# A change to a kernel

A Trainium2 kernel in raw Bass. Each change is traced through the code before it is run; then its result is given, and at the end why.

## The inputs

From the reference program:

~~~python
kernel_name = 'mk_vit_tower_d2_tok_img1024_r4_205bd2'
~~~

The reference program's inputs, by name, type and shape:

~~~text
x: float32 [16, 3, 96, 96]
L0_tok_W_lin: float32 [256, 768]
L0_tok_b_lin: float32 [256]
L0_tok_class_token: float32 [1, 1, 256]
L0_tok_position_embeddings: float32 [1, 37, 256]
L0_attn_Wq: float32 [256, 256]
L0_attn_Wk: float32 [256, 256]
L0_attn_Wv: float32 [256, 256]
L0_attn_Wo: float32 [256, 256]
L0_ffn_w_freq_real: float32 [256, 256]
L0_ffn_w_freq_imag: float32 [256, 256]
L0_ffn_bias: float32 [256]
L1_attn_in_proj_w: float32 [1024, 256]
L1_attn_conv_w: float32 [512, 64, 4]
L1_attn_conv_b: float32 [512]
L1_attn_ln_g: float32 [512]
L1_attn_ln_b: float32 [512]
L1_attn_fc_w: float32 [256, 512]
L1_attn_fc_b: float32 [256]
L1_attn_cproj_w: float32 [512, 256]
L1_attn_cproj_b: float32 [512]
L1_attn_out_w: float32 [256, 512]
L1_ffn_Wr: float32 [256, 16]
L1_ffn_br: float32 [16]
L1_ffn_W1: float32 [16, 256, 1024]
L1_ffn_b1: float32 [16, 1024]
L1_ffn_W2: float32 [16, 1024, 256]
L1_ffn_b2: float32 [16, 256]
~~~

## The kernel

This version passes the check below. Parts that the changes do not touch are left out, as marked.

~~~python
import numpy as np
import concourse.bass as bass
from concourse import mybir
from contextlib import ExitStack
F32 = mybir.dt.float32
BF16 = mybir.dt.bfloat16
I32 = mybir.dt.int32
ALU = mybir.AluOpType
ACT = mybir.ActivationFunctionType
AX = mybir.AxisListType
P = 128
IMAGES = 16
SEQ = 37
TOKENS = IMAGES * SEQ
HALF = TOKENS // 2
D = 256
DB = D // P
PATCH = 768
PB = PATCH // P
HEADS = 16
HD = D // HEADS
HPB = HEADS // DB
INNER = 512
IB = INNER // P
TAPS = 4
PADSEQ = SEQ + TAPS - 1
EPS = 1e-5
EXPERTS = 16
HIDDEN = 1024
HB = HIDDEN // P
PAIRS = 2 * TOKENS
TILES = EXPERTS + (PAIRS - EXPERTS) // P
AHEAD = 2
SLOTS = (TILES + AHEAD + 1) * P
ROWS = [P, P, P, P, TOKENS - 4 * P]
RT = len(ROWS)
LIMITS = (TOKENS - 1) // P + 1
WCOLS = DB * HIDDEN + HB * D + HB
RING = 4
ATT = [(h * HALF + o, n) for h in range(2) for o, n in ((0, 111), (111, 111), (222, 74))]
UNITS = [(t, b) for t in range(len(ATT)) for b in range(4)]
AW = 111
PAIRW = 3 * HD
CONST = {}
def _columns():
    at = 0
    for name, n in (("cos", SEQ), ("sin", SEQ), ("headmask", HPB), ("ident", P), ("means", P), ("ones", P),
                    ("tri", P), ("attmask", AW), ("tri16", EXPERTS + 1), ("slots16", RT * EXPERTS),
                    ("limits", LIMITS), ("iota16", EXPERTS)):
        CONST[name] = (at, n)
        at += n
    return at
NCONST = _columns()
VEC = {}
def _vcolumns():
    at = 0
    for name, n in (("ffn_bias", DB), ("conv_b", IB), ("ln_g", IB), ("ln_b", IB), ("fc_b", DB),
                    ("cproj_b", IB)):
        VEC[name] = (at, n)
        at += n
    return at
NVEC = _vcolumns()
def _jobs():
    def each(name, h, blocks):
        return [(name, h, m) for m in range(blocks)]
    v = [("spec_a", part, j) for part in range(2) for j in range(DB)]
    v += [("mean", 0, 0), ("mean", 0, 1)] + [("spec_m", d) for d in range(DB)]
    v += [(x, h, m, r) for h in range(2) for m in range(DB) for x in ("q", "k") for r in range(2)]
    v += [("fc_bias",)] + [("score", u) for u in range(len(UNITS))]
    v += each("wo", 0, DB) + [("mean", 1, 0)] + each("ffn", 0, DB)
    v += [("wo", 1, 0), ("mean", 2, 0), ("wo", 1, 1), ("mean", 1, 1)] + each("inh", 0, IB)
    v += each("ffn", 1, DB) + [("mean", 2, 1)] + each("inh", 1, IB)
    v += each("conv", 0, IB) + [("conv", 1, 0), ("mean", 3, 0)] + each("conv", 1, IB)[1:]
    v += each("fc", 0, DB) + [("mean", 3, 1)] + each("cproj", 0, IB)
    v += [("fc", 1, 0)] + each("out", 0, DB) + [("fc", 1, 1), ("mean", 4, 0)]
    v += each("cproj", 1, IB) + each("out", 1, DB) + [("mean", 4, 1)]
    v += [("logits",), ("count",), ("slots",), ("starts",), ("gt", 0), ("gt", 1)]
    v += [("b2", t) for t in range(RT)]
    a = each("tok", 0, DB) + each("tok", 1, DB) + [("var", 0, 0), ("var", 0, 1)]
    a += [("v", t) for t in range(len(ATT))]
    a += [("pt", u) for u in range(len(UNITS))]
    a += [("var", 1, 0), ("var", 2, 0), ("var", 1, 1)] + each("gate", 0, IB)
    a += [("var", 2, 1)] + each("gate", 1, IB) + [("var", 3, 0), ("var", 3, 1), ("var", 4, 0)]
    a += [("hrow", t) for t in range(RT - 1)] + [("var", 4, 1), ("hrow", RT - 1)]
    a += [("xrow", t) for t in range(RT)]
    return v, a
NORMS = [(0, 0), (0, 1), (1, 0), (2, 0), (1, 1), (2, 1), (3, 0), (3, 1), (4, 0), (4, 1)]
NORMALISED = [(0, 0), (0, 1), (2, 0), (2, 1), (4, 0), (4, 1)]
VJOBS, AJOBS = _jobs()
VNUM = {k: n for n, k in enumerate(VJOBS)}
ANUM = {k: n for n, k in enumerate(AJOBS)}
VBANKS = ABANKS = 3
def vit_tower_kernel(nc, patches, spec_w, spec_c, tok_w, tok_add, tok_sel, attn_w, consts, vecs,
                     inproj_w, conv_w, fc_w, cproj_w, out_w, router_w, router_b, experts, b2,
                     out):
    ctx = ExitStack()
    with ctx:
        def sb(name, shape, dt=F32):
            return ctx.enter_context(nc.sbuf_tensor(name, shape, dt))
        def sem(name):
            return ctx.enter_context(nc.semaphore(name))
        slot_rows = nc.dram_tensor("slot_rows", [SLOTS, D], F32).ap()
        cst = sb("cst", [P, NCONST])
        vec = sb("vec", [P, NVEC])
# ... lines 105 to 108 left out
        parts, at = [], 0
# ... lines 110 to 112 left out
        tokw, inw, convw, fcw, cprojw = parts
# ... lines 114 to 120 left out
        routerw = sb("routerw", [P, DB, EXPERTS])
        routerb = sb("routerb", [1, EXPERTS])
# ... lines 123 to 126 left out
        sc = patchm[0:AW, 0:8 * AW].rearrange("p (x n) -> p x n", x=2)
        pr = patchm[0:AW, 8 * AW:24 * AW].rearrange("p (x n) -> p x n", x=4)
        prT = patchm[0:AW, 24 * AW:32 * AW].rearrange("p (x n) -> p x n", x=2)
        res = patchm[:, 0:IB * TOKENS].rearrange("p (k n) -> p k n", k=IB)
        base = patchm[:, 0:RT * D].rearrange("p (t c) -> p t c", t=RT)
        xrow = patchm[:, RT * D:2 * RT * D].rearrange("p (t c) -> p t c", t=RT)
        vals = spec[0:AW, 0:len(ATT) * HEADS // 2 * PAIRW].rearrange("p (t a n) -> p t a n", t=len(ATT), n=PAIRW)
        gate = spec[:, 0:IB * TOKENS].rearrange("p (k n) -> p k n", k=IB)
        got = spec[:, 0:RT * D].rearrange("p (t c) -> p t c", t=RT)
        got2 = spec[:, RT * D:2 * RT * D].rearrange("p (t c) -> p t c", t=RT)
        keym = sb("keym", [P, 2 * IB * HALF])
        sq = keym[:, :].rearrange("p (h k n) -> p h k n", h=2, k=IB)
        kheads = wexp[:, 1:4, :].rearrange("p u c -> p (u c)")[:, 0:HEADS * TOKENS].rearrange(
            "p (m e n) -> p m e n", m=DB, e=HPB)
        hid = keym[:, 0:HB * P].rearrange("p (m n) -> p m n", m=HB)
        hpad = attnm[:, 0:IB * IMAGES * PADSEQ].rearrange("p (k i s) -> p k i s", k=IB, i=IMAGES)
        hT = sb("hT", [P, DB, TOKENS])
        xn = sb("xn", [P, DB, TOKENS])
        fcs = xn
        cen = sb("cen", [P, IB, TOKENS])
        qT = cen[:, 0:2, :]
        oT = cen[:, 2:4, :]
        std = sb("std", [P, 2, HALF])
        rstd = sb("rstd", [P, 2, HALF])
        fcb = sb("fcb", [P, DB])
        eps = sb("eps", [P, 1])
        spa = sb("spa", [P, 2, DB, D])
        specm = sb("specm", [P, DB, D])
        kr = sb("kr", [P, DB, HALF])
        rot1 = sb("rot1", [P, HALF])
        rot2 = sb("rot2", [P, HALF])
        identb = sb("identb", [P, P], BF16)
        maskb = sb("maskb", [AW, 4, AW], BF16)
        trib = sb("trib", [P, P], BF16)
# ... lines 161 to 164 left out
        psums = sb("psums", [AW, 2, 4])
        rden = sb("rden", [AW, 2, 4])
        prob = sb("prob", [P, RT, EXPERTS])
        rtmp = sb("rtmp", [P, RT, EXPERTS])
        pick = sb("pick", [P, 2, RT, EXPERTS])
        both = sb("both", [P, RT, EXPERTS], BF16)
        ptmp = sb("ptmp", [P, 2, RT, EXPERTS])
        gates = sb("gates", [P, RT, EXPERTS])
        slotv = sb("slotv", [P, RT, EXPERTS])
        red = sb("red", [P, 5, RT])
# ... lines 175 to 181 left out
        zeros = ysb[:, :]
        def c(name, rows=P):
            at, n = CONST[name]
            return cst[0:rows, at:at + n]
        def vcol(name, m):
            at, _ = VEC[name]
            return vec[:, at + m:at + m + 1]
        bank = [ctx.enter_context(nc.psum_tensor(f"bank{i}", [P, 512], F32)) for i in range(8)]
        vbank, abank, obank = bank[0:3], bank[3:6], bank[6:8]
        xs_bank, up_bank_a, up_bank_b, y_bank = bank[2], bank[3], bank[0], bank[6]
        def vb(key):
            return vbank[VNUM[key] % VBANKS]
        def ab(key):
            return abank[ANUM[key] % ABANKS]
        const_in, spec_in, tok_in, attn_in, rest_in = (
            sem(n) for n in ("const_in", "spec_in", "tok_in", "attn_in", "rest_in"))
        v_full, v_read = sem("v_full"), sem("v_read")
        a_full, a_read = sem("a_full"), sem("a_read")
        squared = sem("squared")
        xn_ready = sem("xn_ready")
# ... lines 202 to 206 left out
        zeros_ready = sem("zeros_ready")
        bf16_consts = sem("bf16_consts")
        q_ready = sem("q_ready")
        probs_ready = sem("probs_ready")
        sums_ready = sem("sums_ready")
        probs_normal = sem("probs_normal")
        pv_done = sem("pv_done")
        o_ready = sem("o_ready")
        dve_step = sem("dve_step")
        fc_folded = sem("fc_folded")
        fc_divided = sem("fc_divided")
        fc_ready = sem("fc_ready")
        shifted = sem("shifted")
        exped = sem("exped")
        picked = sem("picked")
        slots_ready = sem("slots_ready")
        scattered = sem("scattered")
        w_in = [sem(f"w_in{i}") for i in range(RING)]
        xs_first = [sem(f"xs_first{i}") for i in range(AHEAD)]
# ... lines 226 to 238 left out
        def tiles_of(eng, e):
            return (eng.value_load(starts[0:1, bass.ds(e, 1)], min_val=0, max_val=TILES - 1),
                    eng.value_load(starts[0:1, bass.ds(e + 1, 1)], min_val=1, max_val=TILES))
# ... lines 242 to 272 left out
            def expert(e, u, following):
                first, end = tiles_of(sp, e)
                with sp.Fori(first, end) as j:
                    sp.wait_ge(xs_turned, j + (AHEAD + 1))
                    sp.dma_start(xs[:, AHEAD, :], slot_rows[bass.ds((j + (AHEAD + 1)) * P, P), :]).then_inc(xs_in, 16)
                    sp.wait_ge(y_ready, j + 1)
                    sp.dma_start(slot_rows[bass.ds(j * P, P), :], ysb[:, :]).then_inc(y_out, 16)
                if following is not None:
                    sp.dma_start(wexp[:, u, :], experts[bass.ds(following, 1)].rearrange("o p c -> (o p) c")
                                 ).then_inc(w_in[u], 16)
                return end
# ... lines 284 to 333 left out
        def _(pe):
            order = {"v": 0, "a": 0}
            def fill(key):
                if key in VNUM:
                    n = VNUM[key]
                    assert n == order["v"], (key, n, order)
                    order["v"] += 1
                    if n >= VBANKS:
                        pe.wait_ge(v_read, n - VBANKS + 1)
                    return vb(key)
                n = ANUM[key]
                assert n == order["a"], (key, n, order)
                order["a"] += 1
                if n >= ABANKS:
                    pe.wait_ge(a_read, n - ABANKS + 1)
                return ab(key)
            def linear(key, dst, lhs, rhs, more=None):
                pairs = list(zip(lhs, rhs)) + (more or [])
                for k, (l, r) in enumerate(pairs):
                    mm = nc.tensor.matmul(dst, l, r, start=k == 0, stop=k == len(pairs) - 1)
                mm.then_inc(v_full if key in VNUM else a_full, 1)
            def cols(h):
                return slice(h * HALF, (h + 1) * HALF)
            ident, means = c("ident"), c("means")
            def mean(n, h, src, blocks):
                linear(("mean", n, h), fill(("mean", n, h))[:, 0:HALF], [means] * blocks,
                       [src[:, k, cols(h)] for k in range(blocks)])
            def var(n, h, blocks):
                b = fill(("var", n, h))
                pe.wait_ge(squared, NORMS.index((n, h)) + 1)
                linear(("var", n, h), b[:, 0:HALF], [means] * blocks, [sq[:, h, k, :] for k in range(blocks)])
            def read_out(*key):
                if key in VNUM:
                    pe.wait_ge(v_read, VNUM[key] + 1)
                else:
                    pe.wait_ge(a_read, ANUM[key] + 1)
            def dense(name, h, blocks, w, src, depth, first=0):
                for m in blocks:
                    linear((name, h, m), fill((name, h, m))[:, 0:HALF],
                           [w[:, k, first + m * P:first + (m + 1) * P] for k in range(depth)],
                           [src[:, k, cols(h)] for k in range(depth)])
# ... lines 375 to 385 left out
            def spec_m(d):
                b = fill(("spec_m", d))
                ds = slice(d * P, (d + 1) * P)
                linear(("spec_m", d), b[:, 0:D],
                       [spa[:, part, k, ds] for part in range(2) for k in range(DB)],
                       [f[:, k, :] for f in (co, ns) for k in range(DB)])
            pe.wait_ge(tok_in, 64)
            def tok(h, m):
                b = fill(("tok", h, m))
                ms = slice(m * P, (m + 1) * P)
                linear(("tok", h, m), b[:, 0:HALF], [tokw[:, k, ms] for k in range(PB)],
                       [xpatch[:, k, cols(h)] for k in range(PB)],
                       [(tokadd[:, ms], toksel[:, :])])
# ... lines 399 to 413 left out
            for h in range(2):
                pe.wait_ge(xn_ready, h + 1)
                for m in range(DB):
                    ms = slice(m * P, (m + 1) * P)
# ... lines 418 to 424 left out
                    c0, n = ATT[t]
                    linear(("v", t), fill(("v", t))[0:n, 0:D], [xn[:, k, c0:c0 + n] for k in range(DB)],
                           [attnw[:, 4, k, :] for k in range(DB)])
            pe.wait_ge(rest_in, 9 * 16)
            b = fill(("fc_bias",))
            for m in range(DB):
                for k in range(IB):
                    mm = nc.tensor.matmul(b[:, m:m + 1], fcw[:, k, m * P:(m + 1) * P], vcol("ln_b", k),
                                          start=k == 0, stop=k == IB - 1)
            mm.then_inc(v_full, 1)
            pe.wait_ge(bf16_consts, 2)
            for u in range(len(UNITS) + 4):
                if u < len(UNITS):
                    t, four = UNITS[u]
                    c0, n = ATT[t]
                    if four == 0 and t in (0, 3):
                        pe.wait_ge(k_split, 2 + 2 * (t // 3))
                        pe.wait_ge(q_ready, 2 + 2 * (t // 3))
                    b = fill(("score", u))
# ... lines 444 to 446 left out
                    nc.tensor.matmul(b[0:n, 0:4 * n].rearrange("p (a q) -> p a q", a=4), qT[:, m, c0:c0 + n],
                                     kheads[:, m, e:e + 4, c0:c0 + n],
                                     start=False, stop=True).then_inc(v_full, 1)
                if 0 <= u - 3 < len(UNITS):
                    w = u - 3
# ... lines 452 to 454 left out
                    for a in range(4):
                        mm = nc.tensor.transpose(b[0:n, a * n:(a + 1) * n], pr[0:n, w % 4, a * n:(a + 1) * n],
                                                 ident[0:n, 0:n])
                    mm.then_inc(a_full, 1)
                if 0 <= u - 4 < len(UNITS):
                    w = u - 4
                    t, four = UNITS[w]
                    n = ATT[t][1]
                    pe.wait_ge(a_read, ANUM["pt", w] + 1)
                    if four == 0 and t >= 2:
                        pe.wait_ge(o_ready, t - 1)
# ... lines 466 to 500 left out
            dense("inh", 1, range(IB), inw, cen, DB)
            pe.wait_ge(xn_ready, NORMALISED.index((2, 1)) + 1)
            dense("gate", 1, range(IB), inw, xn, DB, INNER)
            def conv(h, m):
                read_out("inh", h, m)
                linear(("conv", h, m), fill(("conv", h, m))[:, 0:HALF].rearrange("p (i s) -> p i s", s=SEQ),
                       [convw[:, m, tap, :] for tap in range(TAPS)],
                       [hpad[:, m, 8 * h:8 * h + 8, tap:tap + SEQ] for tap in range(TAPS)])
# ... lines 509 to 523 left out
            var(3, 1, IB)
            dense("cproj", 0, [3], cprojw, fcs, DB)
            dense("fc", 1, [0], fcw, cen, IB)
            read_out("cproj", 0, 3)
            dense("out", 0, range(DB), outw, cen, IB)
            dense("fc", 1, [1], fcw, cen, IB)
            read_out("out", 0, 1)
            mean(4, 0, hT, DB)
            pe.wait_ge(fc_ready, 2 * DB)
            dense("cproj", 1, [0, 1], cprojw, fcs, DB)
            var(4, 0, DB)
            dense("cproj", 1, [2, 3], cprojw, fcs, DB)
            def rows(name, src, t):
                b = fill((name, t))
                for m in range(DB):
                    mm = nc.tensor.transpose(b[0:ROWS[t], m * P:(m + 1) * P],
                                             src[:, m, t * P:t * P + ROWS[t]], ident)
                mm.then_inc(a_full, 1)
            read_out("cproj", 1, 3)
            rows("hrow", hT, 0)
            dense("out", 1, range(DB), outw, cen, IB)
            rows("hrow", hT, 1)
            read_out("out", 1, 1)
            mean(4, 1, hT, DB)
            rows("hrow", hT, 2)
            rows("hrow", hT, 3)
            var(4, 1, DB)
            rows("hrow", hT, 4)
            rows("xrow", xn, 0)
            rows("xrow", xn, 1)
            b = fill(("logits",))
            for t in range(RT):
                if t == HALF // P:
                    pe.wait_ge(xn_ready, len(NORMALISED))
                ts = slice(t * P, t * P + ROWS[t])
                es = slice(t * EXPERTS, (t + 1) * EXPERTS)
                if ROWS[t] < P:
                    nc.tensor.matmul(b[:, es], c("ones", 1), routerb[:, :], start=True, stop=True)
                nc.tensor.matmul(b[0:ROWS[t], es], c("ones", 1)[:, 0:ROWS[t]], routerb[:, :], start=True, stop=False)
                for k in range(DB):
                    mm = nc.tensor.matmul(b[0:ROWS[t], es], xn[:, k, ts], routerw[:, k, :],
                                          start=False, stop=k == DB - 1)
            mm.then_inc(v_full, 1)
            for t in range(2, RT):
                rows("xrow", xn, t)
            pe.wait_ge(picked, 1)
            b = fill(("count",))
            for t in range(RT):
                mm = nc.tensor.matmul(b[0:EXPERTS, 0:1], both[0:ROWS[t], t, :], onesb[0:ROWS[t], 0:1],
                                      start=t == 0, stop=t == RT - 1)
            mm.then_inc(v_full, 1)
            b = fill(("slots",))[:, 0:RT * EXPERTS]
            nc.tensor.matmul(b, trib[:, :], both[:, :, :].rearrange("p t e -> p (t e)"), start=True, stop=False)
            for t in range(RT - 1):
# ... lines 578 to 581 left out
            for k in range(LIMITS):
                mm = nc.tensor.matmul(b, over[:, k, :], slots16b[:, :], start=False, stop=k == LIMITS - 1)
            mm.then_inc(v_full, 1)
            linear(("starts",), fill(("starts",))[:, 0:EXPERTS + 1], [over[:, k, :] for k in range(LIMITS)],
                   [tri16b[:, :]] * LIMITS)
            pe.wait_ge(picked, 3)
            for g in range(2):
                b = fill(("gt", g))
                for t in ((0, 1, 2, 3), (4,))[g]:
                    mm = nc.tensor.transpose(b[0:EXPERTS, (t % 4) * P:(t % 4 + 1) * P], gates[:, t, :], ident)
                mm.then_inc(v_full, 1)
            for t in range(RT):
                b = fill(("b2", t))
                pe.wait_ge(v_read, VNUM["gt", t // 4] + 1)
                linear(("b2", t), b[0:ROWS[t], 0:D], [gT[:, t * P:t * P + ROWS[t]]], [b2s[:, :]])
            pe.wait_ge(v_read, len(VJOBS))
            pe.wait_ge(a_read, len(AJOBS))
            def turn(rows, j):
                for k in range(DB):
                    mm = nc.tensor.transpose(xs_bank[:, k * P:(k + 1) * P], rows[:, k * P:(k + 1) * P], ident)
                mm.then_inc(xs_turned, 1)
            for j in range(AHEAD):
                pe.wait_ge(xs_first[j], 16)
# ... lines 605 to 608 left out
            with pe.Fori(0, EXPERTS // RING) as g:
                for u in range(RING):
# ... lines 611 to 613 left out
                    with pe.Fori(first, end) as j:
                        pe.wait_ge(w_in[u], g * 16 + 16)
                        pe.wait_ge(xs_copied, j + 1)
                        for up_bank, full, m0 in ((up_bank_a, up_a, 0), (up_bank_b, up_b, 4)):
                            for i in range(4):
                                m = m0 + i
                                for k in range(DB):
                                    mm = nc.tensor.matmul(
                                        up_bank[:, i * P:(i + 1) * P], w1[:, k, m * P:(m + 1) * P],
                                        xsT[:, bass.ds(j, 1), k, :].rearrange("p j n -> p (j n)"),
                                        start=k == 0, stop=k == DB - 1)
                            mm.then_inc(full, 1)
                        pe.wait_ge(xs_in, j * 16 + 16)
                        pe.wait_ge(xs_copied, j + AHEAD)
                        turn(xs[:, AHEAD, :], j)
                        pe.wait_ge(relu_a, j + 1)
                        for m in range(HB):
                            if m == HB // 2:
                                pe.wait_ge(relu_b, j + 1)
                            mm = nc.tensor.matmul(y_bank[:, 0:D], hid[:, m, :], w2[:, m, :],
                                                  start=m == 0, stop=m == HB - 1)
                        mm.then_inc(down, 1)
        @block.scalar
        def _(act):
            def take(key):
                act.wait_ge(a_full, ANUM[key] + 1)
                return ab(key)
            def cols(h):
                return slice(h * HALF, (h + 1) * HALF)
            def square(n, h, blocks):
                act.wait_ge(v_read, VNUM["mean", n, h] + 1)
                nc.scalar.activation(sq[:, h, 0:blocks, :], cen[:, 0:blocks, cols(h)], ACT.Square
                                     ).then_inc(squared, 1)
            def deviation(n, h, blocks):
                nc.scalar.activation(std[:, h, :], take(("var", n, h))[:, 0:HALF], ACT.Sqrt, bias=eps[:, :],
                                     scale=D / (blocks * P)).then_inc(a_read, 1)
            def gates_of(h):
                for m in range(IB):
                    nc.scalar.activation(gate[:, m, cols(h)], take(("gate", h, m))[:, 0:HALF], ACT.Silu
                                         ).then_inc(a_read, 1)
            def fc_of(h):
                for m in range(DB):
                    act.wait_ge(fc_divided, DB * h + m + 1)
                    nc.scalar.activation(fcs[:, m, cols(h)], (rot1, rot2)[m][:, :], ACT.Silu,
                                         bias=fcb[:, m:m + 1]).then_inc(fc_ready, 1)
            def rows(name, dst, t):
                nc.scalar.activation(dst[0:ROWS[t], t, :], take((name, t))[0:ROWS[t], 0:D], ACT.Copy
                                     ).then_inc(a_read, 1)
            for h in range(2):
                for m in range(DB):
                    b = take(("tok", h, m))
                    nc.scalar.activation(hT[:, m, cols(h)], b[:, 0:HALF], ACT.Copy).then_inc(a_read, 1)
            act.wait_ge(eps_ready, 1)
            square(0, 0, DB)
            deviation(0, 0, DB)
            square(0, 1, DB)
            deviation(0, 1, DB)
            act.wait_ge(const_in, 16)
            def split_keys(h, m, heads):
                act.wait_ge(k_rotated, 2 * h + m + 1)
                for e in heads:
                    kk = nc.scalar.activation(kheads[:, m, e, cols(h)], kr[:, m, :], ACT.Copy,
                                              scale=c("headmask")[:, e:e + 1])
                if e == HPB - 1:
                    kk.then_inc(k_split, 1)
            for m in range(DB):
                split_keys(0, m, range(HPB))
            act.wait_ge(vals_zero, 1)
            for t, (c0, n) in enumerate(ATT):
                b = take(("v", t))
                values = b[0:n, 0:D].rearrange("p (a x d) -> p a x d", x=2, d=HD)
                nc.scalar.activation(vals[0:n, t, :, 0:HD], values[:, :, 0, :], ACT.Copy)
                nc.scalar.activation(vals[0:n, t, :, 2 * HD:3 * HD], values[:, :, 1, :], ACT.Copy).then_inc(a_read, 1)
            for u in range(len(UNITS) + 4):
                if u < len(UNITS):
                    n = ATT[UNITS[u][0]][1]
                    act.wait_ge(v_read, VNUM["score", u] + 1)
                    if u >= 4:
                        act.wait_ge(a_full, ANUM["pt", u - 4] + 1)
                    nc.scalar.activation(pr[0:n, u % 4, 0:4 * n], sc[0:n, u % 2, 0:4 * n], ACT.Exp,
                                         scale=HD ** -0.5).then_inc(probs_ready, 1)
                if 0 <= u - 3 < len(UNITS):
                    w = u - 3
                    n = ATT[UNITS[w][0]][1]
                    b = take(("pt", w))
                    if w >= 2:
                        act.wait_ge(pv_done, w - 1)
                    nc.scalar.activation(prT[0:n, w % 2, 0:4 * n], b[0:n, 0:4 * n], ACT.Copy).then_inc(a_read, 1)
                if u < DB * HPB // 2:
                    split_keys(1, 2 * u // HPB, range(2 * u % HPB, 2 * u % HPB + 2))
                if 0 <= u - 4 < len(UNITS) and UNITS[u - 4][1] == 3:
                    t = UNITS[u - 4][0]
                    c0, n = ATT[t]
                    act.wait_ge(pv_done, u - 3)
                    nc.scalar.activation(oT[:, :, c0:c0 + n],
                                         obank[t % 2][:, 0:2 * n].rearrange("p (m n) -> p m n", m=2),
                                         ACT.Copy).then_inc(o_ready, 1)
                if u == len(UNITS) + 1:
                    square(1, 0, DB)
# ... lines 713 to 720 left out
            deviation(2, 1, DB)
            gates_of(1)
            square(3, 0, IB)
            deviation(3, 0, IB)
            fc_of(0)
            square(3, 1, IB)
            deviation(3, 1, IB)
            fc_of(1)
            square(4, 0, DB)
            deviation(4, 0, DB)
            for t in range(RT - 1):
                rows("hrow", base, t)
                if t == 1:
                    square(4, 1, DB)
            deviation(4, 1, DB)
            rows("hrow", base, RT - 1)
            for t in range(RT):
                rows("xrow", xrow, t)
            act.wait_ge(shifted, 1)
            nc.scalar.activation(rtmp[:, :, :], prob[:, :, :], ACT.Exp).then_inc(exped, 1)
            act.wait_ge(slots_ready, 2)
            with act.Fori(0, EXPERTS // RING) as g:
                for u in range(RING):
                    b1 = wexp[:, u, WCOLS - HB:WCOLS]
                    first, end = tiles_of(act, g * RING + u)
                    with act.Fori(first, end) as j:
                        act.wait_ge(up_a, j + 1)
                        for i in range(4):
                            r = nc.scalar.activation(hid[:, i, :], up_bank_a[:, i * P:(i + 1) * P], ACT.Relu,
                                                     bias=b1[:, i:i + 1])
                        r.then_inc(relu_a, 1)
                        act.wait_ge(down, j + 1)
                        act.wait_ge(y_out, j * 16 + 16)
                        nc.scalar.activation(ysb[:, :], y_bank[:, 0:D], ACT.Copy).then_inc(y_ready, 1)
        @block.vector
        def _(dve):
            steps = [0]
            def then(ins):
                steps[0] += 1
                ins.then_inc(dve_step, 1)
                dve.wait_ge(dve_step, steps[0])
            def take(key):
                dve.wait_ge(v_full, VNUM[key] + 1)
                return vb(key)
            def cols(h):
                return slice(h * HALF, (h + 1) * HALF)
            def centre(n, h, x, blocks):
                b = take(("mean", n, h))
                nc.vector.scalar_tensor_tensor(
                    out=cen[:, 0:blocks, cols(h)], in0=b[:, 0:HALF].unsqueeze(1).to_broadcast([P, blocks, HALF]),
                    scalar=-D / (blocks * P), in1=x[:, :, cols(h)], op0=ALU.mult, op1=ALU.add).then_inc(v_read, 1)
            def inverse(n, h):
                dve.wait_ge(a_read, ANUM["var", n, h] + 1)
                then(nc.vector.reciprocal(rstd[:, h, :], std[:, h, :]))
            def normalise(n, h):
                nc.vector.tensor_tensor(xn[:, :, cols(h)], cen[:, 0:DB, cols(h)],
                                        rstd[:, h, :].unsqueeze(1).to_broadcast([P, DB, HALF]), ALU.mult
                                        ).then_inc(xn_ready, 1)
# ... lines 779 to 786 left out
            for part in range(2):
                for j in range(DB):
                    b = take(("spec_a", part, j))
                    nc.vector.tensor_copy(spa[:, part, j, :], b[:, 0:D]).then_inc(v_read, 1)
            centre(0, 0, hT, DB)
            centre(0, 1, hT, DB)
            for d in range(DB):
                b = take(("spec_m", d))
                nc.vector.tensor_scalar(specm[:, d, :], b[:, 0:D], 1.0 / D, None, ALU.mult).then_inc(v_read, 1)
                inverse(0, d)
                normalise(0, d)
            for h in range(2):
                for m in range(DB):
                    for x in ("q", "k"):
# ... lines 801 to 804 left out
                        for r, (tmp, table) in enumerate(((rot1, "cos"), (rot2, "sin"))):
                            b = take((x, h, m, r))
                            nc.vector.tensor_tensor(
                                tmp[:, :].rearrange("p (i s) -> p i s", s=SEQ),
                                b[:, 0:HALF].rearrange("p (i s) -> p i s", s=SEQ),
                                c(table).unsqueeze(1).to_broadcast([P, 8, SEQ]), ALU.mult).then_inc(v_read, 1)
                        dve.wait_ge(v_read, VNUM[x, h, m, 1] + 1)
                        if x == "q":
                            nc.vector.tensor_tensor(qT[:, m, cols(h)], rot1[:, :], rot2[:, :], ALU.add
                                                    ).then_inc(q_ready, 1)
                        else:
                            if h:
                                dve.wait_ge(k_split, m + 1)
                            nc.vector.tensor_tensor(kr[:, m, :], rot1[:, :], rot2[:, :], ALU.add
                                                    ).then_inc(k_rotated, 1)
            dve.wait_ge(rest_in, 9 * 16)
            at, _ = VEC["fc_b"]
            nc.vector.tensor_tensor(fcb[:, :], take(("fc_bias",))[:, 0:DB], vec[:, at:at + DB], ALU.add
                                    ).then_inc(v_read, 1)
            for u in range(len(UNITS) + 1):
                if u < len(UNITS):
                    n = ATT[UNITS[u][0]][1]
                    b = take(("score", u))
                    s4 = b[0:n, 0:4 * n].rearrange("p (a q) -> p a q", a=4)
                    then(nc.vector.tensor_reduce(smax[0:n, u % 3, :], s4, AX.X, ALU.max))
                    if u >= 2:
                        dve.wait_ge(probs_ready, u - 1)
                    nc.vector.tensor_tensor(sc[0:n, u % 2, 0:4 * n].rearrange("p (a q) -> p a q", a=4), s4,
                                            smax[0:n, u % 3, :].unsqueeze(2).to_broadcast([n, 4, n]), ALU.subtract
                                            ).then_inc(v_read, 1)
                if u >= 1:
                    w = u - 1
                    n = ATT[UNITS[w][0]][1]
                    dve.wait_ge(probs_ready, w + 1)
                    then(nc.vector.tensor_reduce(
                        psums[0:n, w % 2, :], pr[0:n, w % 4, 0:4 * n].rearrange("p (a q) -> p a q", a=4), AX.X, ALU.add))
                    if w >= 2:
                        dve.wait_ge(probs_normal, w - 1)
                    nc.vector.reciprocal(rden[0:n, w % 2, :], psums[0:n, w % 2, :]).then_inc(sums_ready, 1)
            def add_to_stream(name, h, m):
                b = take((name, h, m))
                nc.vector.tensor_tensor(hT[:, m, cols(h)], b[:, 0:HALF], hT[:, m, cols(h)], ALU.add
                                        ).then_inc(v_read, 1)
            def ffn(h):
                for m in range(DB):
                    b = take(("ffn", h, m))
                    divided = (rot1, rot2)[m]
                    then(nc.vector.tensor_tensor(divided[:, :], b[:, 0:HALF], rstd[:, h, :], ALU.mult))
                    nc.vector.scalar_tensor_tensor(
                        out=hT[:, m, cols(h)], in0=divided[:, :], scalar=vcol("ffn_bias", m),
                        in1=hT[:, m, cols(h)], op0=ALU.add, op1=ALU.add).then_inc(v_read, 1)
            def inh(h):
                for m in range(IB):
                    b = take(("inh", h, m))
                    nc.vector.tensor_tensor(hpad[:, m, 8 * h:8 * h + 8, TAPS - 1:PADSEQ],
                                            b[:, 0:HALF].rearrange("p (i s) -> p i s", s=SEQ),
                                            rstd[:, h, :].rearrange("p (i s) -> p i s", s=SEQ), ALU.mult
                                            ).then_inc(v_read, 1)
            def conv(h, m):
                b = take(("conv", h, m))
                dve.wait_ge(a_read, ANUM["gate", h, m] + 1)
                nc.vector.scalar_tensor_tensor(out=res[:, m, cols(h)], in0=b[:, 0:HALF], scalar=vcol("conv_b", m),
                                               in1=gate[:, m, cols(h)], op0=ALU.add, op1=ALU.mult
                                               ).then_inc(v_read, 1)
            def fc(h, m):
                b = take(("fc", h, m))
                if h:
                    dve.wait_ge(fc_ready, m + 1)
                nc.vector.tensor_tensor((rot1, rot2)[m][:, :], b[:, 0:HALF], rstd[:, h, :], ALU.mult
                                        ).then_inc(fc_divided, 1)
                dve.wait_ge(fc_divided, DB * h + m + 1)
                dve.sem_inc(v_read, 1)
            def cproj(h):
                for m in range(IB):
                    b = take(("cproj", h, m))
                    nc.vector.scalar_tensor_tensor(out=cen[:, m, cols(h)], in0=b[:, 0:HALF], scalar=vcol("cproj_b", m),
                                                   in1=res[:, m, cols(h)], op0=ALU.add, op1=ALU.add
                                                   ).then_inc(v_read, 1)
# ... lines 883 to 910 left out
            fc(0, 1)
            centre(3, 1, res, IB)
            cproj(0)
            inverse(3, 1)
            fc(1, 0)
            add_to_stream("out", 0, 0)
            add_to_stream("out", 0, 1)
            fc(1, 1)
            centre(4, 0, hT, DB)
            inverse(4, 0)
            normalise(4, 0)
            cproj(1)
            add_to_stream("out", 1, 0)
            add_to_stream("out", 1, 1)
            centre(4, 1, hT, DB)
            inverse(4, 1)
            normalise(4, 1)
            wide = [P, RT, EXPERTS]
            def each(x):
                return x.unsqueeze(2).to_broadcast(wide)
            def over_tiles(x):
                return x.unsqueeze(1).to_broadcast(wide)
            tmp, iota = rtmp[:, :, :], over_tiles(c("iota16"))
            logits = take(("logits",))[:, 0:RT * EXPERTS].rearrange("p (t e) -> p t e", e=EXPERTS)
            src = logits
            for k in range(2):
                then(nc.vector.tensor_reduce(red[:, k, :], src, AX.X, ALU.max))
                then(nc.vector.tensor_tensor(slotv[:, :, :], src, each(red[:, k, :]), ALU.is_equal))
                then(nc.vector.tensor_tensor(slotv[:, :, :], slotv[:, :, :], iota, ALU.mult))
                then(nc.vector.tensor_reduce(red[:, 2 + k, :], slotv[:, :, :], AX.X, ALU.min))
                then(nc.vector.tensor_tensor(pick[:, k, :, :], iota, each(red[:, 2 + k, :]), ALU.is_equal))
                if k == 0:
                    then(nc.vector.scalar_tensor_tensor(out=tmp, in0=pick[:, 0, :, :], scalar=-1e30, in1=logits,
                                                        op0=ALU.mult, op1=ALU.add))
                    src = tmp
            nc.vector.tensor_tensor(both[:, :, :], pick[:, 0, :, :], pick[:, 1, :, :], ALU.add).then_inc(picked, 1)
            then(nc.vector.tensor_tensor(prob[:, :, :], logits, each(red[:, 0, :]), ALU.subtract))
            dve.sem_inc(shifted, 1)
            dve.sem_inc(v_read, 1)
            b = take(("count",))
            then(nc.vector.tensor_tensor(
                over[:, :, :], b[0:EXPERTS, 0:1].unsqueeze(2).to_broadcast([EXPERTS, LIMITS, P]),
                c("limits", EXPERTS).unsqueeze(2).to_broadcast([EXPERTS, LIMITS, P]), ALU.is_gt))
            dve.sem_inc(picked, 1)
            dve.sem_inc(v_read, 1)
            b = take(("slots",))
            both_choices = [P, 2, RT * EXPERTS]
            then(nc.vector.tensor_tensor(ptmp[:, :, :, :].rearrange("p k t e -> p k (t e)"),
# ... lines 959 to 961 left out
            with nc.allow_low_precision(reason="one whole number below 4096 and zeros"):
                nc.vector.tensor_reduce(slot[:, :, :], ptmp[:, :, :, :], AX.X, ALU.add).then_inc(slots_ready, 1)
            b = take(("starts",))
            then(nc.vector.tensor_copy(starts[:, :], b[0:1, 0:EXPERTS + 1]))
# ... lines 966 to 972 left out
            then(nc.vector.tensor_tensor(ptmp[:, :, :, :].rearrange("p k t e -> p k (t e)"),
                                         pick[:, :, :, :].rearrange("p k t e -> p k (t e)"),
                                         prob[:, :, :].rearrange("p t e -> p (t e)").unsqueeze(1)
                                         .to_broadcast(both_choices), ALU.mult))
            nc.vector.tensor_tensor(gates[:, :, :], ptmp[:, 0, :, :], ptmp[:, 1, :, :], ALU.add).then_inc(picked, 1)
            nc.vector.tensor_reduce(gsel[:, :, :], ptmp[:, :, :, :], AX.X, ALU.add)
            for g, n in ((0, 4 * P), (1, ROWS[4])):
                b = take(("gt", g))
                nc.vector.tensor_copy(gT[:, 4 * P * g:4 * P * g + n], b[0:EXPERTS, 0:n]).then_inc(v_read, 1)
            for t in range(RT):
                b = take(("b2", t))
                dve.wait_ge(a_read, ANUM["hrow", t] + 1)
                rows = base[0:ROWS[t], t, :]
                nc.vector.tensor_tensor(rows, b[0:ROWS[t], 0:D], rows, ALU.add).then_inc(v_read, 1)
            def copy_rows(tile):
                nc.vector.tensor_copy(xsT[:, bass.ds(tile, 1), :, :].rearrange("p j k n -> p (j k) n"),
                                      xs_bank[:, 0:D].rearrange("p (k n) -> p k n", k=DB)).then_inc(xs_copied, 1)
# ... lines 990 to 1014 left out
def _constants():
# ... lines 1016 to 1039 left out
    block["slots16"] = np.tile(P * tri16[:, 0:EXPERTS], (1, RT))
    block["limits"] = np.tile(np.array([-1] + [P * k for k in range(1, LIMITS)]), (P, 1))
    block["iota16"] = np.tile(e - EXPERTS, (P, 1))
    consts = np.zeros((P, NCONST), np.float32)
    for name, (at, n) in CONST.items():
# ... lines 1045 to 1051 left out
def _blocks(w):
    return w.reshape(-1, P, w.shape[1]).transpose(1, 0, 2)
def kernel(**inputs):
# ... lines 1055 to 1095 left out
    for name, a in args.items():
        a = _np.ascontiguousarray(a)
        arrays[f"in_{name}"] = a
        aps.append(nc.dram_tensor(f"in_{name}", a.shape, _mybir.dt.from_np(a.dtype), kind="ExternalInput").ap())
    out = nc.dram_tensor("out_0", (TOKENS, D), _mybir.dt.float32, kind="ExternalOutput").ap()
# ... lines 1101 to 1104 left out
~~~

## The check

Each version is built for the chip and then run in the instruction-level simulator with its race detector on. The run must end, and the outputs must be finite and agree with the reference within bounds. A version can fail by a data race, a semaphore race, a deadlock, NaN or inf, wrong values, a read of memory that it has not written, or a refusal by the build. The simulator fills memory that was never written with NaN and refuses most reads of bytes that still belong to an earlier tile. The race detector takes semaphore waits and drains, with what follows from them, as order. Queue order serves between TensorE's matmuls and transposes, except in the row-tile case below; on another engine it does not order a compute instruction's write after an earlier compute instruction's read, whatever the distance. It also counts as data races, when nothing orders them, two engines on one PSUM bank and 32-partition quadrant, reads included; two matmuls from different row tiles of one tiling mode into one bank and quadrant; and two Pool instructions in which different Q7 cores both read or both write the same 16 partitions, the cores being counted from each operand's start partition. A wait on an engine's compute instruction covers its earlier compute instructions. Most reads of SBUF or PSUM bytes last written under another tensor's name are refused, padding included.

## Change 1, to the kernel above

~~~diff
--- before.py
+++ after.py
@@ -80,12 +80,12 @@
     a += [("v", t) for t in range(len(ATT))]
     a += [("pt", u) for u in range(len(UNITS))]
     a += [("var", 1, 0), ("var", 2, 0), ("var", 1, 1)] + each("gate", 0, IB)
-    a += [("var", 2, 1)] + each("gate", 1, IB) + [("var", 3, 0), ("var", 3, 1), ("var", 4, 0)]
-    a += [("hrow", t) for t in range(RT - 1)] + [("var", 4, 1), ("hrow", RT - 1)]
-    a += [("xrow", t) for t in range(RT)]
+    a += [("var", 2, 1)] + each("gate", 1, IB) + [("var", 3, 0), ("var", 3, 1)]
+    a += [("hrow", 0), ("hrow", 1), ("rowvar",)] + [("xrow", t) for t in range(RT)]
+    a += [("hrow", t) for t in range(2, RT)]
     return v, a
 NORMS = [(0, 0), (0, 1), (1, 0), (2, 0), (1, 1), (2, 1), (3, 0), (3, 1), (4, 0), (4, 1)]
-NORMALISED = [(0, 0), (0, 1), (2, 0), (2, 1), (4, 0), (4, 1)]
+NORMALISED = [(0, 0), (0, 1), (2, 0), (2, 1)]
 VJOBS, AJOBS = _jobs()
 VNUM = {k: n for n, k in enumerate(VJOBS)}
 ANUM = {k: n for n, k in enumerate(AJOBS)}
@@ -135,6 +135,7 @@
         got = spec[:, 0:RT * D].rearrange("p (t c) -> p t c", t=RT)
         got2 = spec[:, RT * D:2 * RT * D].rearrange("p (t c) -> p t c", t=RT)
         keym = sb("keym", [P, 2 * IB * HALF])
+        sqlast = keym[:, 0:DB * TOKENS].rearrange("p (k n) -> p k n", k=DB)
         sq = keym[:, :].rearrange("p (h k n) -> p h k n", h=2, k=IB)
         kheads = wexp[:, 1:4, :].rearrange("p u c -> p (u c)")[:, 0:HEADS * TOKENS].rearrange(
             "p (m e n) -> p m e n", m=DB, e=HPB)
@@ -148,6 +149,8 @@
         oT = cen[:, 2:4, :]
         std = sb("std", [P, 2, HALF])
         rstd = sb("rstd", [P, 2, HALF])
+        rowrstd = sb("rowrstd", [P, 2, RT])
+        rbias = sb("rbias", [P, EXPERTS])
         fcb = sb("fcb", [P, DB])
         eps = sb("eps", [P, 1])
         spa = sb("spa", [P, 2, DB, D])
@@ -213,6 +216,7 @@
         pv_done = sem("pv_done")
         o_ready = sem("o_ready")
         dve_step = sem("dve_step")
+        rows_divide = sem("rows_divide")
         fc_folded = sem("fc_folded")
         fc_divided = sem("fc_divided")
         fc_ready = sem("fc_ready")
@@ -431,7 +435,8 @@
                 for k in range(IB):
                     mm = nc.tensor.matmul(b[:, m:m + 1], fcw[:, k, m * P:(m + 1) * P], vcol("ln_b", k),
                                           start=k == 0, stop=k == IB - 1)
-            mm.then_inc(v_full, 1)
+            nc.tensor.matmul(b[:, DB:DB + EXPERTS], c("ones", 1), routerb[:, :], start=True, stop=True
+                             ).then_inc(v_full, 1)
             pe.wait_ge(bf16_consts, 2)
             for u in range(len(UNITS) + 4):
                 if u < len(UNITS):
@@ -530,9 +535,7 @@
             read_out("out", 0, 1)
             mean(4, 0, hT, DB)
             pe.wait_ge(fc_ready, 2 * DB)
-            dense("cproj", 1, [0, 1], cprojw, fcs, DB)
-            var(4, 0, DB)
-            dense("cproj", 1, [2, 3], cprojw, fcs, DB)
+            dense("cproj", 1, range(IB), cprojw, fcs, DB)
             def rows(name, src, t):
                 b = fill((name, t))
                 for m in range(DB):
@@ -543,29 +546,42 @@
             rows("hrow", hT, 0)
             dense("out", 1, range(DB), outw, cen, IB)
             rows("hrow", hT, 1)
-            read_out("out", 1, 1)
-            mean(4, 1, hT, DB)
-            rows("hrow", hT, 2)
-            rows("hrow", hT, 3)
-            var(4, 1, DB)
-            rows("hrow", hT, 4)
-            rows("xrow", xn, 0)
-            rows("xrow", xn, 1)
-            b = fill(("logits",))
-            for t in range(RT):
-                if t == HALF // P:
-                    pe.wait_ge(xn_ready, len(NORMALISED))
-                ts = slice(t * P, t * P + ROWS[t])
+            last_mean = fill(("mean", 4, 1))
+            logits, rowvar = fill(("logits",)), fill(("rowvar",))
+            def router(t):
                 es = slice(t * EXPERTS, (t + 1) * EXPERTS)
                 if ROWS[t] < P:
-                    nc.tensor.matmul(b[:, es], c("ones", 1), routerb[:, :], start=True, stop=True)
-                nc.tensor.matmul(b[0:ROWS[t], es], c("ones", 1)[:, 0:ROWS[t]], routerb[:, :], start=True, stop=False)
+                    nc.tensor.matmul(logits[:, es], c("ones", 1), routerb[:, :], start=True, stop=True)
                 for k in range(DB):
-                    mm = nc.tensor.matmul(b[0:ROWS[t], es], xn[:, k, ts], routerw[:, k, :],
-                                          start=False, stop=k == DB - 1)
+                    mm = nc.tensor.matmul(logits[0:ROWS[t], es], cen[:, k, t * P:t * P + ROWS[t]], routerw[:, k, :],
+                                          start=k == 0, stop=k == DB - 1)
+                return mm
+            def variance(t):
+                if ROWS[t] < P:
+                    nc.tensor.matmul(rowvar[:, t:t + 1], means, means[:, 0:1], start=True, stop=True)
+                for k in range(DB):
+                    mm = nc.tensor.matmul(rowvar[0:ROWS[t], t:t + 1], sqlast[:, k, t * P:t * P + ROWS[t]],
+                                          means[:, 0:1], start=k == 0, stop=k == DB - 1)
+                return mm
+            ahead = HALF // P
+            pe.wait_ge(squared, NORMS.index((4, 0)) + 1)
+            for t in range(ahead):
+                router(t)
+                variance(t)
+            read_out("out", 1, 1)
+            linear(("mean", 4, 1), last_mean[:, 0:HALF], [means] * DB, [hT[:, k, cols(1)] for k in range(DB)])
+            read_out("mean", 4, 1)
+            for t in range(ahead, RT):
+                mm = router(t)
             mm.then_inc(v_full, 1)
+            pe.wait_ge(squared, NORMS.index((4, 1)) + 1)
+            for t in range(ahead, RT):
+                mm = variance(t)
+            mm.then_inc(a_full, 1)
+            for t in range(RT):
+                rows("xrow", cen, t)
             for t in range(2, RT):
-                rows("xrow", xn, t)
+                rows("hrow", hT, t)
             pe.wait_ge(picked, 1)
             b = fill(("count",))
             for t in range(RT):
@@ -642,7 +658,8 @@
                 return slice(h * HALF, (h + 1) * HALF)
             def square(n, h, blocks):
                 act.wait_ge(v_read, VNUM["mean", n, h] + 1)
-                nc.scalar.activation(sq[:, h, 0:blocks, :], cen[:, 0:blocks, cols(h)], ACT.Square
+                dst = sqlast[:, :, cols(h)] if n == 4 else sq[:, h, 0:blocks, :]
+                nc.scalar.activation(dst, cen[:, 0:blocks, cols(h)], ACT.Square
                                      ).then_inc(squared, 1)
             def deviation(n, h, blocks):
                 nc.scalar.activation(std[:, h, :], take(("var", n, h))[:, 0:HALF], ACT.Sqrt, bias=eps[:, :],
@@ -657,8 +674,9 @@
                     nc.scalar.activation(fcs[:, m, cols(h)], (rot1, rot2)[m][:, :], ACT.Silu,
                                          bias=fcb[:, m:m + 1]).then_inc(fc_ready, 1)
             def rows(name, dst, t):
-                nc.scalar.activation(dst[0:ROWS[t], t, :], take((name, t))[0:ROWS[t], 0:D], ACT.Copy
-                                     ).then_inc(a_read, 1)
+                scale = rowrstd[0:ROWS[t], 1, t:t + 1] if name == "xrow" else 1.0
+                nc.scalar.activation(dst[0:ROWS[t], t, :], take((name, t))[0:ROWS[t], 0:D], ACT.Copy,
+                                     scale=scale).then_inc(a_read, 1)
             for h in range(2):
                 for m in range(DB):
                     b = take(("tok", h, m))
@@ -690,8 +708,12 @@
                     act.wait_ge(v_read, VNUM["score", u] + 1)
                     if u >= 4:
                         act.wait_ge(a_full, ANUM["pt", u - 4] + 1)
-                    nc.scalar.activation(pr[0:n, u % 4, 0:4 * n], sc[0:n, u % 2, 0:4 * n], ACT.Exp,
-                                         scale=HD ** -0.5).then_inc(probs_ready, 1)
+                    if u >= 2:
+                        act.wait_ge(sums_ready, u - 1)
+                    for a in range(4):
+                        e = nc.scalar.activation(pr[0:n, u % 4, a * n:(a + 1) * n], sc[0:n, u % 2, a * n:(a + 1) * n],
+                                                 ACT.Exp, scale=HD ** -0.5, accum_out=psums[0:n, u % 2, a:a + 1])
+                    e.then_inc(probs_ready, 1)
                 if 0 <= u - 3 < len(UNITS):
                     w = u - 3
                     n = ATT[UNITS[w][0]][1]
@@ -727,17 +749,18 @@
             deviation(3, 1, IB)
             fc_of(1)
             square(4, 0, DB)
-            deviation(4, 0, DB)
-            for t in range(RT - 1):
-                rows("hrow", base, t)
-                if t == 1:
-                    square(4, 1, DB)
-            deviation(4, 1, DB)
-            rows("hrow", base, RT - 1)
+            rows("hrow", base, 0)
+            rows("hrow", base, 1)
+            square(4, 1, DB)
+            nc.scalar.activation(rowrstd[:, 0, :], take(("rowvar",))[:, 0:RT], ACT.Sqrt, bias=eps[:, :]
+                                 ).then_inc(a_read, 1)
+            act.wait_ge(rows_divide, 1)
             for t in range(RT):
                 rows("xrow", xrow, t)
             act.wait_ge(shifted, 1)
             nc.scalar.activation(rtmp[:, :, :], prob[:, :, :], ACT.Exp).then_inc(exped, 1)
+            for t in range(2, RT):
+                rows("hrow", base, t)
             act.wait_ge(slots_ready, 2)
             with act.Fori(0, EXPERTS // RING) as g:
                 for u in range(RING):
@@ -819,8 +842,9 @@
                                                     ).then_inc(k_rotated, 1)
             dve.wait_ge(rest_in, 9 * 16)
             at, _ = VEC["fc_b"]
-            nc.vector.tensor_tensor(fcb[:, :], take(("fc_bias",))[:, 0:DB], vec[:, at:at + DB], ALU.add
-                                    ).then_inc(v_read, 1)
+            b = take(("fc_bias",))
+            nc.vector.tensor_copy(rbias[:, :], b[:, DB:DB + EXPERTS])
+            nc.vector.tensor_tensor(fcb[:, :], b[:, 0:DB], vec[:, at:at + DB], ALU.add).then_inc(v_read, 1)
             for u in range(len(UNITS) + 1):
                 if u < len(UNITS):
                     n = ATT[UNITS[u][0]][1]
@@ -836,8 +860,6 @@
                     w = u - 1
                     n = ATT[UNITS[w][0]][1]
                     dve.wait_ge(probs_ready, w + 1)
-                    then(nc.vector.tensor_reduce(
-                        psums[0:n, w % 2, :], pr[0:n, w % 4, 0:4 * n].rearrange("p (a q) -> p a q", a=4), AX.X, ALU.add))
                     if w >= 2:
                         dve.wait_ge(probs_normal, w - 1)
                     nc.vector.reciprocal(rden[0:n, w % 2, :], psums[0:n, w % 2, :]).then_inc(sums_ready, 1)
@@ -917,27 +939,32 @@
             add_to_stream("out", 0, 1)
             fc(1, 1)
             centre(4, 0, hT, DB)
-            inverse(4, 0)
-            normalise(4, 0)
             cproj(1)
             add_to_stream("out", 1, 0)
             add_to_stream("out", 1, 1)
             centre(4, 1, hT, DB)
-            inverse(4, 1)
-            normalise(4, 1)
+            dve.wait_ge(a_read, ANUM["rowvar",] + 1)
+            nc.vector.reciprocal(rowrstd[:, 1, :], rowrstd[:, 0, :]).then_inc(rows_divide, 1)
             wide = [P, RT, EXPERTS]
             def each(x):
                 return x.unsqueeze(2).to_broadcast(wide)
             def over_tiles(x):
                 return x.unsqueeze(1).to_broadcast(wide)
             tmp, iota = rtmp[:, :, :], over_tiles(c("iota16"))
-            logits = take(("logits",))[:, 0:RT * EXPERTS].rearrange("p (t e) -> p t e", e=EXPERTS)
+            dve.wait_ge(rows_divide, 1)
+            logits = slotv[:, :, :]
+            then(nc.vector.tensor_tensor(
+                logits, take(("logits",))[:, 0:RT * EXPERTS].rearrange("p (t e) -> p t e", e=EXPERTS),
+                each(rowrstd[:, 1, :]), ALU.mult))
+            dve.sem_inc(v_read, 1)
+            then(nc.vector.tensor_tensor(logits, logits, over_tiles(rbias[:, :]), ALU.add))
+            first = prob[:, :, :]
             src = logits
             for k in range(2):
                 then(nc.vector.tensor_reduce(red[:, k, :], src, AX.X, ALU.max))
-                then(nc.vector.tensor_tensor(slotv[:, :, :], src, each(red[:, k, :]), ALU.is_equal))
-                then(nc.vector.tensor_tensor(slotv[:, :, :], slotv[:, :, :], iota, ALU.mult))
-                then(nc.vector.tensor_reduce(red[:, 2 + k, :], slotv[:, :, :], AX.X, ALU.min))
+                then(nc.vector.tensor_tensor(first, src, each(red[:, k, :]), ALU.is_equal))
+                then(nc.vector.tensor_tensor(first, first, iota, ALU.mult))
+                then(nc.vector.tensor_reduce(red[:, 2 + k, :], first, AX.X, ALU.min))
                 then(nc.vector.tensor_tensor(pick[:, k, :, :], iota, each(red[:, 2 + k, :]), ALU.is_equal))
                 if k == 0:
                     then(nc.vector.scalar_tensor_tensor(out=tmp, in0=pick[:, 0, :, :], scalar=-1e30, in1=logits,
@@ -946,7 +973,6 @@
             nc.vector.tensor_tensor(both[:, :, :], pick[:, 0, :, :], pick[:, 1, :, :], ALU.add).then_inc(picked, 1)
             then(nc.vector.tensor_tensor(prob[:, :, :], logits, each(red[:, 0, :]), ALU.subtract))
             dve.sem_inc(shifted, 1)
-            dve.sem_inc(v_read, 1)
             b = take(("count",))
             then(nc.vector.tensor_tensor(
                 over[:, :, :], b[0:EXPERTS, 0:1].unsqueeze(2).to_broadcast([EXPERTS, LIMITS, P]),
~~~

### Trace

1. Hunks in order.
- `_jobs`: the `var 4` jobs go, `("rowvar",)` appears, and xrow 0-4 come before hrow 2-4. NORMALISED loses both 4s.
- `sqlast` is a view of keym. `rowrstd` and `rbias` are new (40 + 64 bytes a partition), as is semaphore `rows_divide`.
- PE: the fc_bias bank gets a ones x routerb matmul in columns 2:18. The tail is recast as `router`, `variance` and xrow from cen.
- ACT: square(4) writes sqlast, xrow gets a pointer scale, Exp is split in four with `accum_out` in psums, and the tail is reordered.
- DVE: an rbias copy is added, the psums reduce goes, inverse/normalise(4) go, logits are scaled into slotv, and `prob` is scratch.

2. Job numbering. Does PE fill order match AJOBS? tok 0-3, var 4-5, v 6-11, pt 12-35, var 36-38, gate 39-42, var(2,1) 43, gate 44-47, var(3,·) 48-49, hrow0 50, hrow1 51, rowvar 52, xrow 53-57, hrow2-4 58-60. PE fills hrow0, hrow1, `fill(("rowvar",))`, xrow 0-4, hrow 2-4. ACT takes hrow0, hrow1, rowvar, xrow 0-4, then hrow 2-4. All three orders agree, so the assert holds. On the V side PE fills out(1,·), mean(4,1), logits, as in VJOBS.

3. Softmax sums. ACT at u writes psums slot u%2 in four pieces. Only the last increments `probs_ready`, and a wait on it covers the earlier three. DVE waits `probs_ready, w + 1` and takes the reciprocal. Is the rewrite of psums ordered? At u=2 ACT waits `sums_ready` 1, which is reciprocal w=0. At u=10 it waits 9, which is w=8. At u=23 it waits 22, which is w=21. Each is the same parity slot, so the rewrite is ordered.

4. Does that wait close a cycle? Reciprocal w=u-2 runs in DVE iteration u-1. It needs score u-1, `probs_ready` u-1 (exp u-2) and `probs_normal` u-3 (normalisation of unit u-4). None needs exp u. There is no cycle.

5. The removed reduce had a `then`. What did its wait order? smax slot u%3 is rewritten at u and was read by the subtract of u-3. The `then` on the max reduce at u-2 follows that subtract and waits, so it covers it. sc slots still wait on `probs_ready, u - 1`. The rewrite of pr at u still waits for the a_full of pt u-4, and the removed reader of pr leaves nothing to guard. The sum is over n contiguous keys of head a, the same set as before.

6. fc_bias. Columns 0:2 finish first; then `b[:, DB:DB + EXPERTS]` starts with start=True. The Trainium skill's PSUM page says first_mm clears bits and leaves the data, and nothing accumulates in columns 0:2 afterwards. The shapes [1,128] x [1,16] give [128,16] with legal operands. routerb's load is in left-out lines. The wait before is `rest_in, 9 * 16`, and the old logits matmul showed no other wait for routerb in the printed code. DVE's rbias copy precedes the fcb add that increments v_read, so it is covered. rbias is read only after many `then` waits.

7. Let mean(4,1) be V job n. fill(mean) needs v_read n-2, which is cproj(1,3) read. fill(logits) needs n-1, which is out(1,0) read, and that is its bank. DVE may still be reading out(1,1), but bank (n-1)%3 differs from (n+1)%3. fill(rowvar) needs a_read 50, which is var(3,1), the earlier user of abank[1]. ACT's hrow reads are in abank[2] and abank[0]. No bank is shared.

8. Early router tiles: ahead = 296//128 = 2, so columns 0:256 of cen, all in half 0. `squared` 9 means square(4,0) has run, after v_read of mean(4,0), so both cen and sqlast half 0 exist. Tile 2 reads 256:384, across the halves. The router waits `read_out("mean", 4, 1)` and the variance waits squared 10. Meanwhile DVE and ACT write only columns from 296 on. This closes.

9. sqlast geometry. k=0 is at 0:592 and k=1 at 592:1184, both inside the old sq h=0 region. Could square(4,·) overwrite bytes that var(3,0) reads? ACT took var(3,0) in deviation(3,0) first. hid later overwrites 0:1024, on the ACT that has already taken rowvar's a_full. Variance reads are over by then.

10. cen writes. cproj(1) writes half 1 after its v_full, which follows the fc(1,·) matmuls on PE. The read by square(3,1) is covered because var(3,1) waited for squared before those matmuls. centre(4,1) follows the out(1,·) matmuls likewise. The removed inverse/normalise waits protected std, rstd and xn; xn is also fcs, and now nothing rewrites it.

11. patchm views: base and xrow overlay res. The last res read is cproj(1,3), and PE waits for `read_out("cproj", 1, 3)` before hrow0, so every base or xrow write follows it.

12. Padding rows of tile 4 (80-127). The logits columns get ones x routerb over all 128 rows, then rows 0:80 are overwritten with start=True. rowvar gets means x means[:,0:1] first, about 128/65536 if means holds 1/256, which is positive. So Sqrt and reciprocal are finite and every byte DVE reads is written. The old deviation scale with two blocks was 1, equal to the new default.

13. Arithmetic. (cen·W)·rstd + bias equals the old xn·W + bias, with rowrstd[p,1,t] belonging to token 128t+p. xrow scales transposed rows by the same value. Copy with a pointer scale is a form already used in split_keys. DVE reads rowrstd after `rows_divide` 1, and ACT waits for the same. The scaled logits live in slotv and scratch is now prob. slotv is not rewritten before prob = logits - red[:,0]. ACT reads prob only after `shifted`. rtmp's last DVE read precedes that as well.

14. Tail deadlock. ACT: the rowvar sqrt, rows_divide, xrow 0-4, shifted, Exp, hrow 2-4. PE fill of hrow2 needs a_read 56 (xrow2), hrow3 57, hrow4 58; ACT supplies these without needing anything later from PE. `shifted` needs logits and the rowvar sqrt. PE's count needs picked 1 from DVE. DVE's b2 waits for hrow t after gates, which need exped, which ACT gives before hrow 2-4. No cycle.

15. v_read for logits is now raised by `sem_inc` right after the waited multiply, the only PSUM reader. centre(4,1)'s increment came earlier and is covered by that wait. The starts job reuses that bank and needs v_read n+2, which includes this one. The total is unchanged.

16. Left out: the Pool scatter, SP waits, lines 959-961 and 966-972, and the SBUF total. A scatter waiting on xrow by ANUM still works, and a wait for the whole of AJOBS would also be met. The xs loads depend on the scatter, hence on PE having read cen. Growth is 104 bytes.

17. Weighing. No printed line yields a fault. The riskiest new access is ACT's accumulator write into psums against DVE's reciprocal, closed by `act.wait_ge(sums_ready, u - 1)`. Next is the early router on a half-filled cen, closed by squared 9 and `read_out("mean", 4, 1)`. Residual risk lies in unseen users of slotv, hT or the old job names. A pass is forecast.

Verdict before the run: it passes the check (chance of passing: 83 in 100).

### Result

The version passed the check.

## Why change 1 passed

A near version failed with a data race:

~~~text
PsumBankConflict: PSUM bank conflict (core 0): PE WRITE(bank4) and the earlier Activation READ(bank4) both use PSUM bank 4, partitions 0-31, and nothing orders them: the earlier instruction is Activation instruction #207 and engine PE is only synchronized with Activation instructions through #206.
Prior Instruction I-2296 : ACT Activation wait:S[a_full]>=53 out=[dt.float32@rowrstd_set:[[10, 128], [1, 5]]] in=[dt.float32@bank4_set:[[512, 128], [1, 5]], dt.float32@eps_set:[[1, 128], [1, 1]], 1, 0] func=ActivationFunctionType.Sqrt  update:S[a_read]++1
[cut]
~~~

From that version to this one:

~~~diff
--- before.py
+++ after.py
@@ -571,6 +571,4 @@
             read_out("out", 1, 1)
             linear(("mean", 4, 1), last_mean[:, 0:HALF], [means] * DB, [hT[:, k, cols(1)] for k in range(DB)])
-            for t in range(ahead):
-                rows("xrow", cen, t)
             read_out("mean", 4, 1)
             for t in range(ahead, RT):
@@ -581,5 +579,5 @@
                 mm = variance(t)
             mm.then_inc(a_full, 1)
-            for t in range(ahead, RT):
+            for t in range(RT):
                 rows("xrow", cen, t)
             for t in range(2, RT):
~~~

The place most easily broken is the counted semaphore `a_full`. `rowvar` is job 52 in bank 4, and `take(("rowvar",))` waits only for 53. The n-th increment must therefore belong to the n-th job; filling banks in job order is not enough. Here `hrow` 0 and 1 bring the count to 51 and 52. The next increment is `mm.then_inc(a_full, 1)` after the last `variance(t)`, and every `xrow` transpose follows it.

In the near version `rows("xrow", cen, t)` for tiles 0 and 1 stood before the later variance matmuls. Its first increment made the count 53, which released the Sqrt with `wait:S[a_full]>=53` on bank 4 while `rowvar` was unfinished. The message names that Sqrt read and an unordered PE write to bank 4. The write is likely one of `variance(t)` for t >= 2, since the message does not name the matmul. The fill order was legal there too: `xrow` 0 and 1 need `a_read` 51 and 52, which come before the Sqrt's own increment to 53.

The counting rule comes from the code. The bank rule comes from the message and agrees with the Trainium skill's PSUM page, which gives two engines on one bank and quadrant as a collision.

On a chip. No chip run of this version is shown, and a pass in the simulator leaves that open.

The trace in hindsight. The forecast was right. One clause of step 9 is false: it puts the overwrite of `hid` 0:1024 on ACT, but the ACT block writes only `hid[:, i, :]` for `i in range(4)`, which is 0:512. The other half is signalled by `relu_b`, which the printed ACT block never raises, so its writer is in left-out lines. The race does not turn on this. The numbers recount: `rowvar` is job 52, its fill waits for `a_read` 50, and `squared` is awaited at 9 and 10. Step 2 should have decided the case but compared only the fill and take orders. The near version fills in the same order and would have passed that test. No step compared the order of `a_full` increments with AJOBS, although step 2 lists the jobs that such a comparison needs. Steps 3, 8 and 15 soundly close the accumulator, early-router and logits-bank risks. The result settles the doubt of step 16 about space, and, for the simulator only, its doubt about left-out readers and that of step 6 about the load of `routerb`.

To carry over. When a PSUM job is filled early and finished late under one counting semaphore, check that the completing increments, and not only the fills, come in job order. Any later job's increment issued in between releases the reader of the unfinished bank.
